# GNN kernel: in-degree sums split into column-tiled strips, with new scratch rows for the reciprocals and their stores to DRAM

A Trainium2 kernel in raw Bass, reviewed for correctness before it was run.

## The reference

~~~python
import numpy as np
import jax
import jax.numpy as jnp
def _softmax(x, axis=-1):
    return jax.nn.softmax(x, axis=axis)
def _gelu(x):
    return jax.nn.gelu(x, approximate=True)
def _silu(x):
    return jax.nn.silu(x)
def _sigmoid(x):
    return jax.nn.sigmoid(x)
def _layernorm(x, axis=-1, eps=1e-05):
    m = jnp.mean(x, axis=axis, keepdims=True)
    v = jnp.var(x, axis=axis, keepdims=True)
    return (x - m) / jnp.sqrt(v + eps)
def _scatter_add(tgt, idx, src, axis=0):
    return tgt.at[idx].add(src)
def _segment_sum(src, seg, n):
    return jax.ops.segment_sum(src, seg, n)
kernel_name = 'mk_gnn_resnorm_d2_gnn_r32_619fd0'
def setup_inputs(seed: int=0):
    np.random.seed(seed)
    _w = jnp.asarray
    def _rec_inputs():
        import jax
        import jax.numpy as jnp
        _gk = jax.random.key(seed)
        x = -0.000202 + 1 * jax.random.normal(jax.random.fold_in(_gk, 1), (3125, 128), jnp.float32)
        src = jax.random.randint(jax.random.fold_in(_gk, 2), (100000,), 0, 3125, jnp.int32)
        dst = jax.random.randint(jax.random.fold_in(_gk, 3), (100000,), 0, 3125, jnp.int32)
        _o = jnp.argsort(dst, stable=True)
        src = src[_o]
        dst = dst[_o]
        edge_weight = jax.random.uniform(jax.random.fold_in(_gk, 13), (100000,), jnp.float32, 0.0, 1)
        return (x, src, dst, edge_weight)
    x, src, dst, edge_weight = _rec_inputs()
    def _L0_gnn_setup():
        import jax, jax.numpy as jnp
        import numpy as np
        N_NODES = 50000
        N_EDGES = 25000
        HID = 128
        key = jax.random.key(seed)
        ks = jax.random.split(key, 10)
        s_msg = 1.0 / np.sqrt(2 * HID + 1)
        s_u1 = 1.0 / np.sqrt(2 * HID)
        s_u2 = 1.0 / np.sqrt(HID)
        return {'z': jax.random.normal(ks[0], (N_NODES, HID), dtype=jnp.float32), 'edge_weight': jax.random.uniform(ks[1], (N_EDGES,), dtype=jnp.float32), 'edge_src': jax.random.randint(ks[2], (N_EDGES,), 0, N_NODES), 'edge_dst': jax.random.randint(ks[3], (N_EDGES,), 0, N_NODES), 'Wm': jax.random.normal(ks[4], (2 * HID + 1, HID), dtype=jnp.float32) * s_msg, 'bm': jax.random.normal(ks[5], (HID,), dtype=jnp.float32) * s_msg, 'W1': jax.random.normal(ks[6], (2 * HID, HID), dtype=jnp.float32) * s_u1, 'b1': jax.random.normal(ks[7], (HID,), dtype=jnp.float32) * s_u1, 'W2': jax.random.normal(ks[8], (HID, HID), dtype=jnp.float32) * s_u2, 'b2': jax.random.normal(ks[9], (HID,), dtype=jnp.float32) * s_u2}
    _L0_gnn_all = _L0_gnn_setup()
    _L0_gnn_in = {k: v for k, v in _L0_gnn_all.items() if k in ('Wm', 'bm', 'W1', 'b1', 'W2', 'b2')}
    del _L0_gnn_all
    def _L1_gnn_setup():
        import jax, jax.numpy as jnp
        import numpy as np
        N_NODES = 50000
        N_EDGES = 25000
        IN_CH, HID_CH, OUT_CH = (128, 256, 128)
        def _glorot(key, shape):
            fan_in, fan_out = (shape[1], shape[0])
            lim = float(np.sqrt(6.0 / (fan_in + fan_out)))
            return jax.random.uniform(key, shape, jnp.float32, -lim, lim)
        def _sage_conv(x, src, dst, Wl, bl, Wr, n_nodes):
            msg = x[src]
            agg = jax.ops.segment_sum(msg, dst, num_segments=n_nodes)
            deg = jax.ops.segment_sum(jnp.ones((src.shape[0],), x.dtype), dst, num_segments=n_nodes)
            mean = agg / jnp.maximum(deg, 1.0)[:, None]
            return mean @ Wl.T + bl + x @ Wr.T
        key = jax.random.key(seed)
        ks = jax.random.split(key, 8)
        x = jax.random.normal(ks[0], (N_NODES, IN_CH), jnp.float32)
        edge_index = jax.random.randint(ks[1], (2, N_EDGES), 0, N_NODES, jnp.int64)
        return {'x': x, 'edge_index': edge_index, 'W1l': _glorot(ks[2], (HID_CH, IN_CH)), 'b1l': jnp.zeros((HID_CH,), jnp.float32), 'W1r': _glorot(ks[3], (HID_CH, IN_CH)), 'W2l': _glorot(ks[4], (OUT_CH, HID_CH)), 'b2l': jnp.zeros((OUT_CH,), jnp.float32), 'W2r': _glorot(ks[5], (OUT_CH, HID_CH))}
    _L1_gnn_all = _L1_gnn_setup()
    _L1_gnn_in = {k: v for k, v in _L1_gnn_all.items() if k in ('W1l', 'b1l', 'W1r', 'W2l', 'b2l', 'W2r')}
    del _L1_gnn_all
    return {'x': x, 'src': src, 'dst': dst, 'edge_weight': edge_weight, 'L0_gnn_Wm': _L0_gnn_in['Wm'], 'L0_gnn_bm': _L0_gnn_in['bm'], 'L0_gnn_W1': _L0_gnn_in['W1'], 'L0_gnn_b1': _L0_gnn_in['b1'], 'L0_gnn_W2': _L0_gnn_in['W2'], 'L0_gnn_b2': _L0_gnn_in['b2'], 'L1_gnn_W1l': _L1_gnn_in['W1l'], 'L1_gnn_b1l': _L1_gnn_in['b1l'], 'L1_gnn_W1r': _L1_gnn_in['W1r'], 'L1_gnn_W2l': _L1_gnn_in['W2l'], 'L1_gnn_b2l': _L1_gnn_in['b2l'], 'L1_gnn_W2r': _L1_gnn_in['W2r']}
def reference(x, src, dst, edge_weight, L0_gnn_Wm, L0_gnn_bm, L0_gnn_W1, L0_gnn_b1, L0_gnn_W2, L0_gnn_b2, L1_gnn_W1l, L1_gnn_b1l, L1_gnn_W1r, L1_gnn_W2l, L1_gnn_b2l, L1_gnn_W2r):
    import jax
    import jax.numpy as jnp
    def _L0_gnn_ref(z, edge_weight, edge_src, edge_dst, Wm, bm, W1, b1, W2, b2):
        import jax, jax.numpy as jnp
        import numpy as np
        N_NODES = 50000
        N_EDGES = 25000
        HID = 128
        n, H = z.shape
        Wd, Ws, ww = (Wm[:H], Wm[H:2 * H], Wm[2 * H])
        msgs = z[edge_dst] @ Wd + z[edge_src] @ Ws + edge_weight[:, None] * ww[None, :] + bm
        agg = jax.ops.segment_max(msgs, edge_dst, num_segments=n)
        deg = jax.ops.segment_sum(jnp.ones_like(edge_weight), edge_dst, num_segments=n)
        agg = jnp.where(deg[:, None] > 0, agg, jnp.zeros((), dtype=z.dtype))
        W1a, W1b = (W1[:H], W1[H:])
        hidden = jax.nn.relu(z @ W1a + agg @ W1b + b1)
        return hidden @ W2 + b2
    def _L1_gnn_ref(x, edge_index, W1l, b1l, W1r, W2l, b2l, W2r):
        import jax, jax.numpy as jnp
        import numpy as np
        N_NODES = 50000
        N_EDGES = 25000
        IN_CH, HID_CH, OUT_CH = (128, 256, 128)
        def _glorot(key, shape):
            fan_in, fan_out = (shape[1], shape[0])
            lim = float(np.sqrt(6.0 / (fan_in + fan_out)))
            return jax.random.uniform(key, shape, jnp.float32, -lim, lim)
        def _sage_conv(x, src, dst, Wl, bl, Wr, n_nodes):
            msg = x[src]
            agg = jax.ops.segment_sum(msg, dst, num_segments=n_nodes)
            deg = jax.ops.segment_sum(jnp.ones((src.shape[0],), x.dtype), dst, num_segments=n_nodes)
            mean = agg / jnp.maximum(deg, 1.0)[:, None]
            return mean @ Wl.T + bl + x @ Wr.T
        src, dst = (edge_index[0], edge_index[1])
        n = x.shape[0]
        h = _sage_conv(x, src, dst, W1l, b1l, W1r, n)
        h = jax.nn.relu(h)
        out = _sage_conv(h, src, dst, W2l, b2l, W2r, n)
        return out
    edge_index = jnp.stack([src, dst])
    x = _layernorm(x + _L0_gnn_ref(x, edge_weight, src, dst, L0_gnn_Wm, L0_gnn_bm, L0_gnn_W1, L0_gnn_b1, L0_gnn_W2, L0_gnn_b2), axis=-1)
    x = _layernorm(x + _L1_gnn_ref(x, edge_index, L1_gnn_W1l, L1_gnn_b1l, L1_gnn_W1r, L1_gnn_W2l, L1_gnn_b2l, L1_gnn_W2r), axis=-1)
    return x
_drawn_inputs = setup_inputs
def setup_inputs(seed=0):
    import zlib
    import numpy as np
    out = dict(_drawn_inputs(seed))
    spreads = {'L1_gnn_b1l': (0.0, 0.1), 'L1_gnn_b2l': (0.0, 0.1)}
    factors = {'edge_weight': 8.0}
    for name, (base, spread) in spreads.items():
        noise = np.random.default_rng([zlib.crc32(name.encode()), seed]).standard_normal(out[name].shape)
        drawn = base * np.exp(spread * noise) if base else spread * noise
        out[name] = jnp.asarray(drawn.astype(out[name].dtype))
    for name, factor in factors.items():
        out[name] = (out[name] * factor).astype(out[name].dtype)
    return out
~~~

## The kernel before

This version passed the check below.

Parts that the change does not touch are left out, as marked.

~~~python
import concourse.bass as bass
from concourse import mybir
from contextlib import ExitStack
P = 128
N = 3125
F = 128
HID2 = 256
E = 100000
NT = -(-N // P)
LASTN = N - (NT - 1) * P
SB = 256
NS = -(-E // SB)
LASTE = E - (NS - 1) * SB
NG = -(-NS // 2)
BB = -(-NS // P)
BLAST = NS - (BB - 1) * P
EW = 2 * NG * SB
W = 13
COLS = NT * W
AW = N + W
AWORDS = NT * AW // 2
HR = 4
GR = 4
RAW = 5
MR = 2
WR = 2
RC = 16
XG = 4
NX = -(-NT // XG)
NODST = 4095
BIG = 1.7e38
EPS = 1e-5
SLACK = 32
NBL = -(-N // 512)
LATE = NT - 3
ROWS = 4
LOAD = 8
STEP = -(-P // ROWS)
OWN = tuple(range(STEP + 6, NG - 2, STEP))
MERGED = 22 * P
ORDER = (0, 1, 2, 3, 4, 5, 6)
PAIRS = [(t, min(2, NT - t)) for j in ORDER for t in range(4 * j, min(4 * j + 4, NT), 2)]
PAIR_STARTS = [t for t, m in PAIRS]
SOURCES = [h for t, m in PAIRS for h in range(t, t + m)]
CHUNKS = ((0, 4), (4, 8), (8, 12), (12, 16), (16, 20), (20, 23), (23, NT))
MOST = 18
CR = 8
WIDE = 8
PICKS = ((17, 7), (28, 17), (37, 28), (48, 37), (60, 50), (80, 71), (93, 85))
PICKED = tuple(g for g, _ in PICKS)
CENTER = 1562
SPLITS = ((3, 0, 8), (4, 8, 16), (5, 16, 24), (5, 24, NT))
HOTS = 4
ROW = AW // 2
SPARE = 801
NODES = "a source node, which is below N"
STARTS = "a superbatch's first destination node, which is below N"
def size(t):
    return LASTN if t == NT - 1 else P
def last_group(t):
    return min(NG - 1, 8 * t + 9)
def turn(t):
    return NG if t == NT - 1 else last_group(t)
def span(j):
    return (512 * j, 512 * j + 512) if j < 5 else (2560, MERGED) if j == 5 else (MERGED, N)
def columns(j):
    return CHUNKS[j][0] * P, min(CHUNKS[j][1] * P, N)
def parts_of(j):
    t0, t1 = CHUNKS[j]
    whole = min(t1, NT - 1) - t0
    return [(t0, whole, P)] + ([(NT - 1, 1, LASTN)] if t1 == NT else [])
def plan():
    made = []
    for p in range(4):
        s = 32 * p + 38
        for q in range(p):
            made.append((s, p, 4 * q, 4 * q + 4, True))
            s += 2
        s = max(s, 32 * p + 49)
        for j in range(p + 1):
            made.append((s, j, 4 * p, 4 * p + 4, j == 0))
            s += 2
    for j in range(4):
        made.append((162 + j, j, 16, 18, j == 0))
    for q in range(4):
        made.append((166 + 2 * q, 4, 4 * q, 4 * q + 4, True))
    for j in range(4):
        made.append((177 + j, j, 18, 20, j == 0))
    made.append((181, 4, 16, 20, True))
    for n, q in enumerate((4, 0, 1, 2, 3)):
        made.append((183 + n, 5, 4 * q, 4 * q + 4, n > 0))
    for j in range(6):
        made.append((190 + j, j, 20, LATE, j == 0))
    return made
PIECES = plan()
LOADS = [c for c, p in enumerate(PIECES) if p[4]]
DEGREES = [(32 * p + 61 + i, p, 5 * i, 5 * i + 5) for p in range(4) for i in range(5)]
DEGREES += [(174, 4, 0, 8), (175, 4, 8, 16), (176, 4, 16, NT), (188, 5, 0, NT), (NG + 3, 6, 0, NT)]
DEGREE_SLOTS = [k for k, _, _, h1 in DEGREES if h1 == NT]
DRAIN = ((NG + 2, 0, 4), (NG + 5, 4, 8), (NG + 6, 8, 12), (NG + 8, 12, 18), (NG + 9, 18, LATE))
def landings(g):
    return sum(0 if i in PICKED else 4 - (i in OWN) for i in range(g % GR, g + 1, GR))
def hots(k):
    return [(i, h) for i, (g, a) in enumerate(PICKS) if a <= k < g
            for h in range(NT * (k - a) // (g - a), NT * (k - a + 1) // (g - a))]
def picked_before(k):
    return max([g for g in PICKED if g < k], default=-1)
def supers(g):
    return range(2 * g, min(2 * g + 2, NS))
def edges(g):
    return len(supers(g)) * SB
def gnn_kernel(nc, x, src, dst, w, Wm, bm, W1, b1, W2, b2, W1lT, b1l, W1rT, W2lT, b2l, W2rT, out):
    f32, i32, bf16, f16, f32r = mybir.dt.float32, mybir.dt.int32, mybir.dt.bfloat16, mybir.dt.float16, mybir.dt.float32r
    ALU, ACT = mybir.AluOpType, mybir.ActivationFunctionType
    def dram(name, shape, dt=f32):
        return nc.dram_tensor(name, shape, dt, kind="Internal").ap()
    zs_d = dram("zs_d", [NT * P, F])
    x1_d = dram("x1_d", [NT * P, F])
    r_d = dram("r_d", [NT * P, F])
    g_d = dram("g_d", [NT * P, F])
    parts_d = dram("parts_d", [NT * P, 3 * F], bf16)
    zr_d = dram("zr_d", [2 * P, NT * P])
    scale_d = dram("scale_d", [1, NT * P])
    mask_d = dram("mask_d", [1, EW + SB], bf16)
    wp_d = dram("wp_d", [9, EW], bf16)
# ... lines 126 to 128 left out
    with ctx:
        def sb(name, shape, dt=f32):
            return ctx.enter_context(nc.sbuf_tensor(name, shape, dt))
        def sem(name):
            return ctx.enter_context(nc.semaphore(name))
# ... lines 134 to 172 left out
        adj_at = -(-nc.sbuf_base // 32) * 32
        adj_w = sb("adj_w", [P, AWORDS])
        adj = adj_w[:, :].bitcast(bf16).rearrange("p (h n) -> p h n", n=AW)
        (xin, xT, zs_s, dst_i, src_i, w_s, dst_f, src_f, hi_i, hi_f, lo_f, rel, key_f, ends_f, key3_f, key2_f, res,
         wp_s, mask_s, io_i, num_i, num_f, dn_i, dn_f, bad, over, wd, wdT, ww_row, ww_res, ww_p, none_s, count_e, all_i) = carve(
            adj_w,
            (f32, NT, F), (f32, NT * P), (f32, NT, F),
            (i32, BB, SB), (i32, BB, SB), (f32, BB, SB), (f32, BB, SB), (f32, BB, SB), (i32, BB, SB), (f32, BB, SB),
# ... lines 181 to 183 left out
            (f32, F), (f32, F), (bf16, 3, F), (bf16, 2), (f32, BB), (i32, NT))
        high_at, low_at = ROW - 2 * F, ROW - F
        zs_raw = adj_w.rearrange("p (h n) -> p h n", n=ROW)[:, :, low_at:ROW]
        zs_r = [nc.alloc_sbuf_tensor_at(f"zs_r{n}", [P, (h1 - h0) * ROW], f32r, offset=adj_at + 4 * h0 * ROW)[:, :]
                .rearrange("p (h n) -> p h n", n=ROW) for n, (_, h0, h1) in enumerate(SPLITS)]
        zs_high = [z[:, :, high_at:low_at] for z in zs_r]
        zs_low = [z[:, :, low_at:ROW] for z in zs_r]
        def spare(row, n, lead=0):
            return slice(row * ROW + SPARE + lead, row * ROW + SPARE + lead + n)
        key_i = adj_w[:, spare(0, 512)].bitcast(i32)
        key_w = adj_w[:, spare(1, 512)]
        keys = [adj_w[:, spare(2, 256, 256 * i)].bitcast(f16) for i in range(2)]
        hot_b = [adj_w[:, spare(3 + i // 2, 256, 256 * (i % 2))].bitcast(bf16) for i in range(HOTS)]
        hot_r = [nc.alloc_sbuf_tensor_at(f"hot_r{i}", [P, 512], f32r, offset=adj_at + 32 * ((ROW * (5 + i) + SPARE) // 8))[:, :]
                 for i in range(HOTS)]
        AREA = 15776
        area_at = -(-nc.sbuf_base // 32) * 32
        area = sb("area", [P, AREA])
        (aggT, xr0, xTt, _, tmp, hT, pt, zr, xr1, edge,
         src_n, lo_n, key_n, key3_n, key2_n, gring, hot_l, hot_d, hot_x, S, St, mask, sel, i_key, i_hi, i_rel, quad, raw_w) = carve(
            area,
            (f32, AW), (f32, F), (f32, P), (bf16, P), (f32, P), (f32, P), (bf16, 3, F), (f32, 2, P), (f32, P), (bf16, WR, 512),
            (i32, 2, NS), (f32, 2, NS), (f32, 2, NS), (bf16, 2, 2 * NG), (bf16, NS + 1),
            (f32, GR * 4, F),
            (bf16, HR, 2, P), (bf16, HR, 2, COLS), (bf16, HR, NT + 1),
            (f32, 2, 512), (f32, 512), (bf16, MR, 512), (f32, 2, 2, 2, W),
            (f16, COLS + 1), (bf16, NT + 1), (bf16, W + 1), (bf16, 4, 3 * F), (f32, 1024))
        raw_l = raw_w.rearrange("p (a b) -> p a b", b=512)
        quads = quad, raw_w[:, 0:6 * F].bitcast(bf16).rearrange("p (a b) -> p a b", b=3 * F)
        own = raw_w[:, 6 * F:8 * F].rearrange("p (a f) -> p a f", f=F)
        ws = quad.rearrange("p a b -> p (a b)").bitcast(f32)[:, 0:F]
        def raw(g):
            return aggT[:, 512 * g:512 * g + 512] if g < 3 else raw_l[:, g - 3, :]
        wp9 = edge[0:9]
        d0_r = edge[64:65].bitcast(i32).rearrange("p a b -> p (a b)")
        own_r = edge[96:97].bitcast(i32)
        def scale_row(j):
            n = span(j)[1] - span(j)[0]
            if j < 5:
                return edge[32:33].bitcast(f32).rearrange("p a b -> p (a b)")[:, 0:n]
            at = 6 * F if j == 5 else 1024 - 349
            return raw_w[32:33, at:at + n]
        (_, x1_0, b2b, _, w1l, w2_0, gparts, late, zrT, hB, w2_1, sc_0, sc_1, x1_1) = carve(
            area,
            (f32, AW), (f32, 2, 2, F), (f32, F), (f32, 512), (f32, HID2), (f32, HID2),
            (bf16, NT, 3 * F), (bf16, NT - 20, 3 * F), (f32, 2, 512), (f32, 2, 2, 512), (f32, HID2), (f32, 512),
            (f32, 512), (f32, 2, 2, F))
        G_AT = AW + 5 * F + 512 + 2 * HID2
        RING_AT = G_AT + NT * 3 * F // 2
        def rounded(name, shape, at):
            return nc.alloc_sbuf_tensor_at(name, shape, f32r, offset=-(-(area_at + 4 * at) // 32) * 32)
        g_most = rounded("g_most", [P, MOST, 2, F], G_AT)
        g_few = rounded("g_few", [P, NT - MOST, 2, F], 0)
        counts = rounded("counts", [P, CR, 512], RING_AT)
        def g_of(h):
            n = SOURCES.index(h)
            return g_most[:, n] if n < MOST else g_few[:, n - MOST]
        def g_pair(n):
            t, m = PAIRS[n]
            at = SOURCES.index(t)
            return g_most[0:size(t), at:at + m] if at < MOST else g_few[0:size(t), at - MOST:at - MOST + m]
        w2lr, scT = (w2_0, w2_1), (sc_0, sc_1)
        def x1g(n):
            return (x1_0, x1_1)[n % 4 // 2][:, n % 2]
        def part(h):
            return gparts[:, h, :] if h < 20 else late[:, h - 20, :]
# ... lines 250 to 263 left out
        (q_idx, q_mask, q_wp, q_on, q_rows, q_S, q_carry, q_out, node_i, node, q_dst_i, q_dst, q_junk, q_acc, q_cnt, q_has, q_scl,
         q_end, q_e, q_x, q_xT, q_a, q_aT, q_h, q_y, q_o, q_r, q_wd, q_w1l, q_w2l, q_w2r, q_bm, q_b2l, q_one) = carve(
            adj_w,
            (i32, 2), (bf16, SB), (bf16, SB), (f32, SB), (f32, 2, F), (f32, SB), (f32, 1), (f32, 2, P), (i32, NT), (f32, NT),
            (i32, SB), (f32, SB), (f32, 2 * NT, SB), (f32, 2, NT), (f32, 2, NT), (f32, NT), (f32, NT),
            (i32, NT), (f32, F), (f32, F), (f32, P), (f32, F), (f32, P), (f32, 2, P), (f32, F), (f32, F), (f32, F),
            (f32, F), (f32, HID2), (f32, 2, F), (f32, 2, F), (f32, F), (f32, F), (f32, P))
        bank = [ctx.enter_context(nc.psum_tensor(f"bank{i}", [P, 512], f32)) for i in range(8)]
        T_BANK, S_BANK, L_BANK, A_BANK, M0, M1 = bank[0:2], bank[2], bank[3], bank[4:6], bank[6], bank[7]
        clean, consts, order = sem("clean"), sem("consts"), sem("order")
        l_x = [sem(f"l_x{i}") for i in range(4)]
# ... lines 275 to 319 left out
        IN, LANDED = 96, 32
        PE_RUN, ACT_RUN, DVE_RUN = 2 * NS, NS, 3 * NS + 1
        PE_TILE, ACT_TILE, DVE_TILE = (5, 3, 0), (4, 2, 1), (7, 2, 5)
        DVE_COUNT = 3 * NS + 5
# ... lines 324 to 344 left out
        SLOTS = NG + 5 + 17
# ... lines 346 to 357 left out
        LAST = len(CHUNKS)
        @block.sync
        def _(sp):
# ... lines 361 to 408 left out
                sp.dma_start(mask[:, i, 0:n], mask_d[0:1, 512 * g:512 * g + n].broadcast_to([P, n])).then_inc(l_mask[i], 16)
                if g >= WR:
                    sp.wait_ge(t_ps, g - WR + 1)
                sp.dma_start(wp9[:, g % WR, 0:n], wp_d[:, 512 * g:512 * g + n]).then_inc(l_wp[g % WR], 16)
            sp.wait_ge(mask_st, 16 * (BB + 1))
            sp.wait_ge(wp_st0, 48)
            load_edges(0)
            load_edges(1)
            sp.wait_ge(w_ready, 1)
            for c in range(1, BB):
                store_weights(c, wp_st)
            def usual():
                def load_quad(n, stored):
                    _, _, h0, h1, _ = PIECES[LOADS[n]]
                    if n >= 2:
                        sp.wait_ge(piece_ps, LOADS[n - 1])
                    sp.wait_ge(x1_st, 32 * stored)
                    sp.dma_start(quads[n % 2][:, 0:h1 - h0, :], tiled(parts_d, h0, h1 - h0)).then_inc(l_quad[n % 2], 16)
                def load_tile(t):
                    if t >= 2:
                        sp.wait_ge(y_sb, t - 1)
                    sp.dma_start(x_rows(t)[0:size(t), :], x[t * P:t * P + size(t), :]).then_inc(l_xr[t % 2], 16)
                def store_scale(j):
                    sp.wait_ge(scale_sb, j + 1)
                    sp.dma_start(scale_d[0:1, span(j)[0]:span(j)[1]], scale_row(j)).then_inc(scale_st, 16)
                def store_x1(t):
                    k = size(t)
                    sp.wait_ge(x1_sb, t + 1)
                    sp.dma_start(x1_d[t * P:t * P + k, :], hid(t)[0:k, :]).then_inc(x1_st, 16)
                    if t < NT - 2:
                        sp.wait_ge(parts_sb, t + 1)
                        sp.dma_start(parts_d[t * P:t * P + k, :], pt[0:k, :, :].rearrange("p a f -> p (a f)")).then_inc(x1_st, 16)
                def store_zr(t):
                    k = size(t)
                    sp.wait_ge(zr_sb, t + 1)
                    sp.dma_start(zr_d.rearrange("(a p) n -> p a n", p=P)[:, :, t * P:t * P + k], zr_of(t)[:, :, 0:k]).then_inc(zr_st, 16)
                nodes = []
                def own_rows(k):
                    for i, g in enumerate(OWN):
                        at = (4 * g + 3) * P
                        if k == g - STEP - 2:
                            if i >= 2:
                                sp.wait_ge(t_ps, OWN[i - 2] + 1)
                            sp.dma_start(own_r[:, i % 2, 0:P], src[at:at + P].rearrange("(o e) -> o e", o=1)).then_inc(l_own_r, 16)
                        for r in range(max(0, (k - g + STEP) * ROWS), min(P, (k - g + STEP + 1) * ROWS)):
                            if r == 0:
                                sp.wait_ge(l_own_r, 16 * (i + 1))
                            if r % LOAD == 0:
                                nodes[:] = nc.values_load_multi_w_load_instructions(
# ... lines 458 to 502 left out
                store_zr(NT - 3)
                sp.wait_ge(scale_st, 16 * 6)
                for tile, table in ((w1l[:, :], W1lT), (w2_0[:, 0:F], W2lT[0:P, :]), (w2_0[:, F:2 * F], W2rT[0:P, :]),
                                    (w2_1[:, 0:F], W2lT[P:2 * P, :]), (w2_1[:, F:2 * F], W2rT[P:2 * P, :])):
                    sp.dma_start(tile, table).then_inc(l_tail, 16)
                def load_scale(i):
# ... lines 509 to 511 left out
                    if j >= 5:
                        sp.wait_ge(scale_st, 16 * NBL)
                    sp.dma_start(scT[i % 2][:, 0:width(j)],
                                 scale_d[0:1, 512 * j:512 * j + width(j)].broadcast_to([P, width(j)])).then_inc(l_sc[i % 2], 16)
                def load_zr(i):
                    j = ORDER[i]
# ... lines 518 to 561 left out
                def load_scales(j):
                    a, b = columns(j)
                    if j >= 2:
                        sp.wait_ge(scaled, j - 1)
                    sp.dma_start(scT[j % 2][:, 0:b - a], scale_d[0:1, a:b].broadcast_to([P, b - a])).then_inc(l_s2[j % 2], 16)
                def load_rx(j):
                    if j >= 2:
# ... lines 569 to 659 left out
        def _(act):
# ... lines 661 to 700 left out
            def copy_raw(g):
                act.wait_ge(raw_ps, g + 1)
                nc.scalar.copy(raw(g), L_BANK[:, :]).then_inc(raw_sb, 1)
            copy_raw(0)
            for n, (u, tile) in enumerate(((0, lo_n), (1, lo_n), (0, key_n), (1, key_n), (0, key3_n), (1, key3_n))):
# ... lines 706 to 722 left out
            def usual():
# ... lines 724 to 805 left out
                def cast(u):
# ... lines 807 to 810 left out
                    else:
                        act.wait_ge(gr_ps, len(PAIRS))
                    nc.scalar.copy(counts[0:size(SOURCES[i]), u % CR, 0:b - a], adj[0:size(SOURCES[i]), SOURCES[i], a:b]).then_inc(cast_act, 1)
                def roots_of(j):
                    act.wait_ge(z_var, j + 1)
# ... lines 816 to 869 left out
        def _(pool):
# ... lines 871 to 893 left out
            def usual():
                for g in range(RAW, NG):
                    gathers(g)
                def cast(u):
# ... lines 898 to 903 left out
                    else:
                        pool.wait_ge(l1_ps, NBL)
                        pool.wait_ge(h1_pre, NBL)
                    nc.gpsimd.tensor_copy(counts[0:size(SOURCES[i]), u % CR, 0:b - a], adj[0:size(SOURCES[i]), SOURCES[i], a:b]).then_inc(cast_pool, 1)
                for u in range(LAST * NT):
                    if caster(u) == "pool":
# ... lines 910 to 942 left out
        def _(dve):
# ... lines 944 to 1019 left out
            nc.vector.scalar_tensor_tensor(bad[:, 5, :].unsqueeze(2), first, 2.0 * SLACK, num_f[:, :].unsqueeze(2), ALU.subtract, ALU.is_gt)
            link(nc.vector.tensor_scalar(over[0:1, 2:3], dst_f[0:1, 0, 0:1], 0.0, None, ALU.is_gt))
            nc.vector.tensor_tensor(bad[:, 4, :], bad[:, 0, :], count_e[:, :], ALU.is_gt)
            link(nc.vector.tensor_scalar(bad[:, 0, :], bad[:, 0, :], float(W - 1), None, ALU.is_gt))
            nc.vector.tensor_reduce(over[:, 0:1], bad[:, :, 0:BB - 1], mybir.AxisListType.XY, ALU.add)
            link(nc.vector.tensor_reduce(over[0:BLAST, 1:2], bad[0:BLAST, :, BB - 1:BB], mybir.AxisListType.XY, ALU.add))
            link(nc.vector.tensor_reduce(over[:, 3:4], over[:, 0:3], mybir.AxisListType.X, ALU.add))
            nc.vector.tensor_scalar(over[:, 3:4], over[:, 3:4], 1.0, None, ALU.min).then_inc(bad_ready, 1)
            dve.wait_ge(bad_ps, 1)
            nc.vector.tensor_copy(large[0:1, 0:1], bank[4][0:1, 0:1]).then_inc(large_ready, 1)
# ... lines 1030 to 1033 left out
            def usual():
                def one_hots(g):
                    for s in supers(g):
# ... lines 1037 to 1039 left out
                        for u in range(2):
                            nc.vector.tensor_scalar(hot_l[:, r, u, :], i_key[:, 0:P], lo_n[:, u, s:s + 1], None, ALU.is_equal)
                            nc.vector.tensor_scalar(hot_d[:, r, u, :], i_key[:, 0:COLS], key_n[:, u, s:s + 1], None, ALU.is_equal)
                        nc.vector.tensor_scalar(hot_x[:, r, 0:NT], i_hi[:, 0:NT], key2_n[:, s:s + 1], None, ALU.is_equal).then_inc(made, 1)
                def pick(g):
                    if g >= 2:
                        dve.wait_ge(ae_ps, 2 * (g - 1))
                    lasts = key3_n[:, :, 2 * g:2 * g + 2].unsqueeze(3).broadcast_to([P, 2, 2, W])
                    near = i_rel[:, 0:W].unsqueeze(1).unsqueeze(1).broadcast_to([P, 2, 2, W])
                    nc.vector.tensor_tensor(sel[:, g % 2, :, :, :], near, lasts, ALU.is_equal).then_inc(picked, 1)
                def scan(g):
                    n = edges(g)
                    dve.wait_ge(t_ps, g + 1)
                    dve.wait_ge(l_mask[g % MR], 16 * (g // MR + 1))
                    if g:
                        dve.wait_ge(scanned, g)
                    nc.vector.tensor_tensor_scan(S[:, g % 2, 0:n], mask[:, g % MR, 0:n], (L_BANK if g in PICKED else T_BANK[g % 2])[:, 0:n],
                                                 S[:, (g + 1) % 2, 511:512] if g else 0.0, ALU.min, ALU.max).then_inc(scanned, 1)
                def add_piece(c, j, first):
                    a, b = span(j)
                    acc, made_by = aggT[:, a:b], (bank[0] if j == 6 else L_BANK)
                    dve.wait_ge(piece_ps, c + 1)
                    if c:
                        dve.wait_ge(acc_sb, c)
                    if first:
                        nc.vector.tensor_copy(acc, made_by[:, 0:b - a]).then_inc(acc_sb, 1)
                    else:
                        nc.vector.tensor_tensor(acc, made_by[:, 0:b - a], acc, ALU.add).then_inc(acc_sb, 1)
                def degree_row(j):
                    dve.wait_ge(deg_ps, j + 1)
                    if j and j != 5:
                        dve.wait_ge(scale_st, 16 * j)
                    row = scale_row(j)
                    nc.vector.tensor_scalar(row, L_BANK[32:33, 0:span(j)[1] - span(j)[0]], 1.0, None, ALU.max).then_inc(deg_sb, 1)
                def scale_from(j):
                    dve.wait_ge(deg_sb, j + 1)
                    row = scale_row(j)
                    nc.vector.reciprocal(row, row).then_inc(scale_sb, 1)
                def hidden(t):
                    k = size(t)
                    dve.wait_ge(v_ps, t + 1)
                    if 0 < t < NT - 1:
                        dve.wait_ge(x1_st, 32 * t)
                        dve.wait_ge(parts_sb, t)
                        dve.wait_ge(x1T_sb, t)
                    nc.vector.tensor_scalar(hid(t)[:, 0:k], M0[:, 0:k], c0_c, 0.0, ALU.add, ALU.max).then_inc(hid_sb, 1)
                def stats(t):
                    k = size(t)
                    y = tmp[0:k, :]
                    dve.wait_ge(o_ps, t + 1)
                    if t:
                        dve.wait_ge(parts_sb, t)
                    nc.vector.tensor_tensor(y, M0[0:k, 2 * P:2 * P + F], x_rows(t)[0:k, :], ALU.add).then_inc(y_sb, 1)
                    dve.wait_ge(y_sb, t + 1)
                    link(nc.vector.tensor_tensor(y, y, b2_c[0:k, :], ALU.add))
                    link(nc.vector.bn_stats(st[0:k, 0, :], y))
                    nc.vector.bn_aggr(mv[0:k, 0, :], st[0:k, 0, :]).then_inc(var_sb, 1)
                def normed(t):
                    k = size(t)
                    dve.wait_ge(sd_sb, t + 1)
                    link(nc.vector.reciprocal(rs[0:k, 0:1], sd[0:k, 0:1]))
                    nc.vector.tensor_scalar(hid(t)[0:k, :], tmp[0:k, :], mv[0:k, 0, 0:1], rs[0:k, 0:1], ALU.subtract, ALU.mult).then_inc(x1_sb, 1)
                def three_parts(t):
# ... lines 1103 to 1115 left out
                def key_of(i):
                    dve.wait_ge(key_float, i + 1)
                    nc.vector.tensor_scalar(keys[i % 2], key_w, float(CENTER), None, ALU.subtract).then_inc(keyed, 1)
                def make_hot(i, h):
                    u = NT * i + h
                    dve.wait_ge(keyed, i + 1)
                    if u >= HOTS:
                        dve.wait_ge(hot_cast, u - HOTS + 1)
                    nc.vector.tensor_scalar(hot_b[u % HOTS], keys[i % 2], node_c[:, h:h + 1], None, ALU.is_equal).then_inc(hot_made, 1)
                for k in range(SLOTS):
                    if k < NG:
                        scan(k)
                    for c, s, j, h0, h1, _ in pieces(k, 1) + pieces(k):
                        if (s if j == 5 else s + (h1 - h0) // 2 - 1) == k:
                            add_piece(c, j, j not in [p[1] for p in PIECES[:c]])
                    if slots(k, 1) is not None:
                        pick(k - 1)
                        one_hots(k - 1)
# ... lines 1134 to 1186 left out
                def cast(u):
# ... lines 1188 to 1191 left out
                    else:
                        dve.wait_ge(gr_ps, len(PAIRS))
                    nc.vector.tensor_copy(counts[0:size(SOURCES[i]), u % CR, 0:b - a], adj[0:size(SOURCES[i]), SOURCES[i], a:b]).then_inc(cast_dve, 1)
                mean(0)
                for j in range(NBL + 1):
# ... lines 1197 to 1261 left out
            def general():
# ... lines 1263 to 1267 left out
                def run(q, i):
                    at = dve_at(q) + 1
                    dve.wait_ge(q_pe, i * 2 + (pe_at(q) + 1))
                    dve.wait_ge(q_dve, i * 3 + at)
                    nc.vector.tensor_scalar(q_on[:, :], q_mask[:, :], 0.0, None, ALU.is_gt).then_inc(q_dve, 1)
                    dve.wait_ge(q_dve, i * 3 + (at + 1))
                    m, op0, op1 = (q_mask, ALU.min, ALU.max) if q == 0 else (q_on, ALU.mult, ALU.add)
# ... lines 1275 to 1299 left out
                def normal(at, k, sums):
# ... lines 1301 to 1304 left out
                    dve.wait_ge(q_act, sums)
                    nc.vector.reciprocal(rs[0:k, 0:1], sd[0:k, 0:1]).then_inc(q_dve, 1)
                    dve.wait_ge(q_dve, at + 3)
                    nc.vector.tensor_scalar(q_o[0:k, :], q_y[0:k, :], mv[0:k, 0, 0:1], rs[0:k, 0:1], ALU.subtract, ALU.mult).then_inc(q_dve, 1)
# ... lines 1309 to 1317 left out
                dve.wait_ge(q_dve, at + 1)
                nc.vector.tensor_scalar(q_has[:, :], q_scl[:, :], 1.0, None, ALU.min).then_inc(q_dve, 1)
                dve.wait_ge(q_dve, at + 2)
                nc.vector.tensor_scalar(q_scl[:, :], q_scl[:, :], 1.0, None, ALU.max).then_inc(q_dve, 1)
                dve.wait_ge(q_dve, at + 3)
                nc.vector.reciprocal(q_scl[:, :], q_scl[:, :]).then_inc(q_dve, 1)
                dve.wait_ge(q_dve, at + 4)
                nc.vector.tensor_tensor(q_scl[:, :], q_scl[:, :], q_has[:, :], ALU.mult).then_inc(q_dve, 1)
                for t in range(NT):
# ... lines 1327 to 1331 left out
                    dve.wait_ge(q_dve, at + 1)
                    nc.vector.tensor_scalar(q_a[0:k, :], q_a[0:k, :], q_has[0:k, t:t + 1], None, ALU.mult).then_inc(q_dve, 1)
                    dve.wait_ge(q_pe, pe_now + 5)
                    nc.vector.tensor_tensor(q_y[0:k, :], bank[4][0:k, 0:F], q_x[0:k, :], ALU.add).then_inc(q_dve, 1)
# ... lines 1336 to 1339 left out
                for t in range(NT):
                    k, at, pe_now = size(t), dve_at(2) - NT * 2 + 2 * t, pe_at(1) + PE_RUN + 3 * t
                    dve.wait_ge(q_ends[1], 16 * t + 16)
                    dve.wait_ge(q_tile[1], 48 * t + 16)
                    nc.vector.tensor_scalar(q_a[0:k, :], q_e[0:k, :], q_scl[0:k, t:t + 1], None, ALU.mult).then_inc(q_dve, 1)
                    dve.wait_ge(q_pe, pe_now + 3)
                    nc.vector.tensor_copy(q_o[0:k, :], bank[4][0:k, 0:F])
# ... lines 1347 to 1357 left out
        def _(pe):
# ... lines 1359 to 1372 left out
            def sources(j):
# ... lines 1374 to 1379 left out
                last.then_inc(zs_ps, 1)
            def natural(n, rows, u):
                b = bank[(6, 7, 0, 1)[n % 4]]
                if n in (2, 3):
# ... lines 1384 to 1403 left out
            def rows_T(g):
                n, o = edges(g), T_BANK[g % 2]
                pe.wait_ge(l_wp[g % WR], 16 * (g // WR + 1))
                if g in PICKED:
                    nc.tensor.matmul(L_BANK[:, :], ww9[0:9, :], wp9[:, g % WR, 0:n], start=False, stop=True).then_inc(t_ps, 1)
                    return
                nc.tensor.matmul(o[:, 0:n], ww9[0:9, :], wp9[:, g % WR, 0:n], start=True, stop=False)
# ... lines 1411 to 1453 left out
            def usual():
# ... lines 1455 to 1460 left out
                def adjacent(g):
                    pe.wait_ge(made, supers(g)[-1] + 1)
                    for s in supers(g):
# ... lines 1464 to 1466 left out
                        for u in range(2):
                            last = nc.tensor.matmul(o[:, 0:COLS], hot_l[:, r, u, :], hot_d[:, r, u, :], start=u == 0,
                                                    stop=u == 1 and s == 0)
                        if s:
                            last = nc.tensor.matmul(o[:, 0:COLS].rearrange("p (h w) -> p h w", w=W)[:, :, 0], hot_l[:, q, 1, :],
                                                    hot_x[:, q, 0:NT], start=False, stop=True)
                    pe.wait_ge(st_sb, g + 1)
                    for s in supers(g):
                        o = A_BANK[s % 2]
                        for u in range(2):
                            b = s % 2 * 2 + u
                            last = nc.tensor.matmul(o[:, 384:384 + WIDE * W].rearrange("p (n w) -> p n w", w=W), St[:, b * P:(b + 1) * P],
                                                    sel[:, g % 2, u, s % 2, :].unsqueeze(1).broadcast_to([P, WIDE, W]),
                                                    start=u == 0, stop=u == 1)
                        last.then_inc(ae_ps, 1)
                def x_turned(t):
                    k = size(t)
                    pe.wait_ge(l_xr[t % 2], 16 * (t // 2 + 1))
                    if t:
                        pe.wait_ge(xr_sb, t)
                    if t >= 2:
                        pe.wait_ge(zr_sb, t - 1)
                    nc.tensor.transpose(M1[:, P:P + k], x_rows(t)[0:k, :], ident[0:k, 0:k]).then_inc(xr_ps, 1)
                def degree(j, h0, h1):
                    a, b = span(j)
                    if h0 == 0:
                        pe.wait_ge(scanned, picked_before(DEGREE_SLOTS[j] + 1) + 1)
                        pe.wait_ge(ae_sb, NS if j == 6 else supers(last_group(b // P - 1))[-1] + 1)
                        pe.wait_ge(acc_sb, len([p for p in PIECES if p[0] < DEGREE_SLOTS[j]]))
                    for h in range(h0, h1):
                        last = nc.tensor.matmul(L_BANK[:, 0:b - a], ones_b[:, :], adj[:, h, a:b], start=h == 0, stop=h == NT - 1)
                    if h1 == NT:
                        last.then_inc(deg_ps, 1)
                def values(t):
                    k = size(t)
                    pe.wait_ge(xr_sb, t + 1)
                    pe.wait_ge(ae_sb, supers(last_group(t))[-1] + 1)
                    if t:
                        pe.wait_ge(y_sb, t)
                        pe.wait_ge(x1T_sb, t - 1 if t == NT - 1 else t)
                    nc.tensor.matmul(M0[:, 0:k], wc[:, :], xTt[:, 0:k], start=True, stop=False)
                    nc.tensor.matmul(M0[:, 0:k], w1b[:, :], aggT[:, t * P:t * P + k], start=False, stop=True).then_inc(v_ps, 1)
                def outputs(t):
                    k = size(t)
                    pe.wait_ge(hid_sb, t + 1)
                    if t:
                        pe.wait_ge(y_sb, t)
                    nc.tensor.matmul(M0[0:k, 2 * P:2 * P + F], hid(t)[:, 0:k], w2[:, :], start=True, stop=True).then_inc(o_ps, 1)
                def x1_transposed(t):
                    k = size(t)
                    pe.wait_ge(x1_sb, t + 1)
                    pe.wait_ge(y_sb, min(t + 1, NT - 1) + (t >= NT - 2))
                    if t:
                        pe.wait_ge(x1T_sb, t)
                    nc.tensor.transpose(M0[:, 384:384 + k], hid(t)[0:k, :], ident[0:k, 0:k]).then_inc(x1_T, 1)
                def roots(t):
                    k = size(t)
                    pe.wait_ge(x1T_sb, t + 1)
                    pe.wait_ge(xr_sb, min(t + 2, NT))
                    if t:
                        pe.wait_ge(zr_sb, t)
                    for a in range(2):
                        last = nc.tensor.matmul(M1[:, (2 + a) * P:(2 + a) * P + k], w1r[:, a * P:(a + 1) * P], zr_of(t)[:, 0, 0:k], start=True, stop=True)
                    last.then_inc(zr_ps, 1)
                def products_of(o, a, b, h, row, start, stop):
                    k = size(h)
                    for i in range(3):
                        last = nc.tensor.matmul(o[:, 0:b - a], row[0:k, i * F:(i + 1) * F], adj[0:k, h, a:b],
                                                start=start and i == 0, stop=stop and i == 2)
                    return last
                def half_piece(c, j, h0, h1, at):
                    n = len([i for i in LOADS if i <= c]) - 1
                    if at == h0:
                        pe.wait_ge(l_quad[n % 2], 16 * (n // 2 + 1))
                        pe.wait_ge(scanned, picked_before(PIECES[c][0]) + 1)
                        pe.wait_ge(ae_sb, supers(last_group(span(j)[1] // P - 1))[-1] + 1)
                        if c:
                            pe.wait_ge(acc_sb, c)
                        rows = len([k for k in DEGREE_SLOTS if k < PIECES[c][0]])
                        if rows:
                            pe.wait_ge(deg_sb, rows)
                    for h in (at, at + 1):
                        last = products_of(L_BANK, *span(j), h, quads[n % 2][:, h - h0, :], h == h0, h == h1 - 1)
                    if at + 2 == h1:
                        last.then_inc(piece_ps, 1)
                def pick_rows(i, h):
                    u, n = NT * i + h, size(h)
                    if h == 0:
# ... lines 1555 to 1563 left out
                        if rows:
                            pe.wait_ge(deg_sb, rows)
                    pe.wait_ge(hot_cast, u + 1)
                    at = [b for b, (_, h0, h1) in enumerate(SPLITS) if h0 <= h < h1][0]
# ... lines 1568 to 1631 left out
                def hidden(i):
                    n = width(ORDER[i])
                    pe.wait_ge(l_tail, 80)
                    pe.wait_ge(deg_sb, NBL)
                    pe.wait_ge(mean_sb, i + 1)
                    if i:
# ... lines 1638 to 1742 left out
_INS = ["x", "src", "dst", "edge_weight", "L0_gnn_Wm", "L0_gnn_bm", "L0_gnn_W1", "L0_gnn_b1", "L0_gnn_W2", "L0_gnn_b2",
        "L1_gnn_W1l", "L1_gnn_b1l", "L1_gnn_W1r", "L1_gnn_W2l", "L1_gnn_b2l", "L1_gnn_W2r"]
_TRANSPOSED = ["L1_gnn_W1l", "L1_gnn_W1r", "L1_gnn_W2l", "L1_gnn_W2r"]
def kernel(**inputs):
# ... lines 1747 to 1752 left out
    for name in _INS:
# ... lines 1754 to 1756 left out
        args.append(nc.dram_tensor(f"in_{name}_dram", a.shape, _mybir.dt.from_np(a.dtype), kind="ExternalInput").ap())
    args.append(nc.dram_tensor("out_0_dram", (N, F), _mybir.dt.float32, kind="ExternalOutput").ap())
# ... lines 1759 to 1762 left out
~~~

## The change

The in-degree of each node is a ones-vector matmul over the adjacency counts, followed by a clamp and a reciprocal. The old form gave a 512-wide row on one partition, which kept VectorE and the store on a single lane. The change cuts each span into three or four strips, sends each strip to its own 32-column tile of the PE array and its own PSUM quadrant, and runs clamp and reciprocal on 128, 64 or 103 columns instead of 512, 256 or 309. The degree work of the first four spans takes three slots instead of five, and the results sit in idle parts of the adjacency buffer and of `raw_w` until they are stored.

~~~diff
--- before.py
+++ after.py
@@ -93,9 +93,9 @@
         made.append((190 + j, j, 20, LATE, j == 0))
     return made
 PIECES = plan()
 LOADS = [c for c, p in enumerate(PIECES) if p[4]]
-DEGREES = [(32 * p + 61 + i, p, 5 * i, 5 * i + 5) for p in range(4) for i in range(5)]
+DEGREES = [(32 * p + 61 + i, p, 9 * i, min(9 * i + 9, NT)) for p in range(4) for i in range(3)]
 DEGREES += [(174, 4, 0, 8), (175, 4, 8, 16), (176, 4, 16, NT), (188, 5, 0, NT), (NG + 3, 6, 0, NT)]
 DEGREE_SLOTS = [k for k, _, _, h1 in DEGREES if h1 == NT]
 DRAIN = ((NG + 2, 0, 4), (NG + 5, 4, 8), (NG + 6, 8, 12), (NG + 8, 12, 18), (NG + 9, 18, LATE))
 def landings(g):
@@ -216,14 +216,18 @@
             return aggT[:, 512 * g:512 * g + 512] if g < 3 else raw_l[:, g - 3, :]
         wp9 = edge[0:9]
         d0_r = edge[64:65].bitcast(i32).rearrange("p a b -> p (a b)")
         own_r = edge[96:97].bitcast(i32)
-        def scale_row(j):
-            n = span(j)[1] - span(j)[0]
-            if j < 5:
-                return edge[32:33].bitcast(f32).rearrange("p a b -> p (a b)")[:, 0:n]
-            at = 6 * F if j == 5 else 1024 - 349
-            return raw_w[32:33, at:at + n]
+        def strips(j):
+            a, b = span(j)
+            n = 3 if j == 6 else 4
+            return n, (b - a) // n
+        def degree_rows(j):
+            if j < 4:
+                at = 24 * ROW + (1185 if j < 3 else ROW - P)
+                return adj_w[:, at:at + P]
+            at = 6 * F if j == 5 else 7 * F
+            return raw_w[:, at:at + F]
         (_, x1_0, b2b, _, w1l, w2_0, gparts, late, zrT, hB, w2_1, sc_0, sc_1, x1_1) = carve(
             area,
             (f32, AW), (f32, 2, 2, F), (f32, F), (f32, 512), (f32, HID2), (f32, HID2),
             (bf16, NT, 3 * F), (bf16, NT - 20, 3 * F), (f32, 2, 512), (f32, 2, 2, 512), (f32, HID2), (f32, 512),
@@ -429,9 +433,11 @@
                         sp.wait_ge(y_sb, t - 1)
                     sp.dma_start(x_rows(t)[0:size(t), :], x[t * P:t * P + size(t), :]).then_inc(l_xr[t % 2], 16)
                 def store_scale(j):
                     sp.wait_ge(scale_sb, j + 1)
-                    sp.dma_start(scale_d[0:1, span(j)[0]:span(j)[1]], scale_row(j)).then_inc(scale_st, 16)
+                    n, w = strips(j)
+                    rows = degree_rows(j)[0:32 * n:32, 0:w]
+                    sp.dma_start(scale_d[0:1, span(j)[0]:span(j)[1]].rearrange("o (q c) -> (o q) c", c=w), rows).then_inc(scale_st, 16)
                 def store_x1(t):
                     k = size(t)
                     sp.wait_ge(x1_sb, t + 1)
                     sp.dma_start(x1_d[t * P:t * P + k, :], hid(t)[0:k, :]).then_inc(x1_st, 16)
@@ -1065,17 +1071,18 @@
                         nc.vector.tensor_copy(acc, made_by[:, 0:b - a]).then_inc(acc_sb, 1)
                     else:
                         nc.vector.tensor_tensor(acc, made_by[:, 0:b - a], acc, ALU.add).then_inc(acc_sb, 1)
                 def degree_row(j):
+                    n, w = strips(j)
                     dve.wait_ge(deg_ps, j + 1)
-                    if j and j != 5:
-                        dve.wait_ge(scale_st, 16 * j)
-                    row = scale_row(j)
-                    nc.vector.tensor_scalar(row, L_BANK[32:33, 0:span(j)[1] - span(j)[0]], 1.0, None, ALU.max).then_inc(deg_sb, 1)
+                    if j in (1, 2, 6):
+                        dve.wait_ge(scale_st, 16 * min(j, 5))
+                    nc.vector.tensor_scalar(degree_rows(j)[0:32 * n, 0:w], L_BANK[0:32 * n, 0:w], 1.0, None, ALU.max).then_inc(deg_sb, 1)
                 def scale_from(j):
+                    n, w = strips(j)
                     dve.wait_ge(deg_sb, j + 1)
-                    row = scale_row(j)
-                    nc.vector.reciprocal(row, row).then_inc(scale_sb, 1)
+                    rows = degree_rows(j)[0:32 * n, 0:w]
+                    nc.vector.reciprocal(rows, rows).then_inc(scale_sb, 1)
                 def hidden(t):
                     k = size(t)
                     dve.wait_ge(v_ps, t + 1)
                     if 0 < t < NT - 1:
@@ -1492,10 +1499,13 @@
                     if h0 == 0:
                         pe.wait_ge(scanned, picked_before(DEGREE_SLOTS[j] + 1) + 1)
                         pe.wait_ge(ae_sb, NS if j == 6 else supers(last_group(b // P - 1))[-1] + 1)
                         pe.wait_ge(acc_sb, len([p for p in PIECES if p[0] < DEGREE_SLOTS[j]]))
+                    n, w = strips(j)
                     for h in range(h0, h1):
-                        last = nc.tensor.matmul(L_BANK[:, 0:b - a], ones_b[:, :], adj[:, h, a:b], start=h == 0, stop=h == NT - 1)
+                        for q in range(n):
+                            last = nc.tensor.matmul(L_BANK[32 * q:32 * q + 32, 0:w], ones_b[:, 0:32], adj[:, h, a + w * q:a + w * q + w],
+                                                    start=h == 0, stop=h == NT - 1, tile_position=(0, 32 * q))
                     if h1 == NT:
                         last.then_inc(deg_ps, 1)
                 def values(t):
                     k = size(t)
~~~

## The check

The check is the build for the chip, then a run in the instruction-level simulator with its race detector on. The run must end, and the outputs must be finite and agree with the reference within bounds. The ways it can end:

A. it passes
B. a data race: two accesses to the same memory (SBUF, PSUM or DRAM) that nothing orders, a PSUM bank conflict among them
C. a semaphore race: a wait that different increments can meet, or an increment or clear that is not ordered with a wait and can change what the wait sees
D. deadlock or hang: instructions wait on each other for ever, whether the build finds the cycle, the simulator stops, or the run times out
E. NaN or inf turns up in an output or on the way
F. wrong values: finite, but they differ from the reference by more than the check allows
G. a read of memory that was never written or still holds another tile's data, or an access out of bounds
H. the build refuses the kernel: no space, an operand or instruction that the hardware rules do not allow, or a check of the builder such as low-precision accumulation
I. the chip stops the program with an error

## The review, before the run

**Shapes.** `strips(j)` gives 4×128 for j<5, 4×64 for j=5 (2560..2816) and 3×103 for j=6 (2816..3125). All divide exactly. Partition 32q holds columns a+wq onward, and the store reads `[0:32 * n:32, 0:w]` into `(o q) c`, so the order in `scale_d` is unchanged. The partition step of 32 on a DMA operand and the merge of a size-1 `o` are small build risks.

**PSUM.** The strips start at partitions 0/32/64/96 with matching `tile_position`. The Trainium skill's page "PSUM — Partial Sum Buffer" puts the zero region at bank × written quadrants, so `start=h == 0` in one strip does not clear another's bits. All 32 rows of each quadrant are written, so `L_BANK[0:32 * n, 0:w]` reads no unwritten bytes. The last matmul carries `deg_ps`. Safe.

**Slots.** The h ranges are 0–9, 9–18 and 18–25. `DEGREE_SLOTS` becomes 63, 95, 127, 159, 176, 188, 199. No piece starts in the freed slots: the neighbours are 49/70, 83/102, 117/134 and 151/162. The `acc_sb`, `deg_sb` and `picked_before` counts are unchanged. Safe.

**Scratch in `raw_w`.** j=4 and j=6 use 7F:8F (`own[1]`, last consumed at group 134). j=5 uses 6F:7F (`own[0]`, last consumed at 166). DVE has passed `t_ps` for those groups before it writes. Both lie beyond `x1_1`, which ends near offset 675. Safe in placement.

**Scratch in `adj_w`, the least trusted place.** ROW is 1569. For j<3 the scratch is words 1185..1313 of row 24, which are bf16 columns 2370..2626 of `adj[:, 24]`. For j=3 it is words 1441..1569, columns 2882..3138. Earlier users are clear: the `spare` rows stop at row 8, and `zs_low` of h=24 is last used for pick 93.

These bytes are later overwritten by the adjacency evacuation, which writes W=13 columns at each superbatch's first destination. With 32 edges per node, column 2358 is reached near edge 75,456, superbatch 294, group 147. Column 2870 is reached near group 179.

DVE's writes precede that evacuation through `made` → `adjacent` → `ae_ps`. The store DMA also reads the bytes, and its end is known through `scale_st`. The waits are now `if j in (1, 2, 6)`: 16 before row 1, 32 before row 2, and nothing more until row 6 at about slot 199.

- Through `scale_st`, the j=2 store (after slot 127) needs 48 before group 147, and no visible line waits for it.
- Through `scale_st`, the j=3 store needs 64 before about group 179, and nothing visible waits for it either.
- SP's `wait_ge(scale_st, 16 * 6)` comes after the slot work and guards the `w1l`/`w2_0` loads.

The old row lived on partition 32 of `edge`, which nothing else overwrote before that wait of 96, so the evacuation needed no such edge. Later mask loads on the SP queue do not supply it by their place in the queue alone. The skill's page "DMA: Bandwidth & Descriptors" says completion is not FIFO per issuing engine and only the full semaphore count proves a transfer done. In wall time the store finishes many slots earlier, so the values should be right, but no happens-before edge through `scale_st` is visible. One could exist in the unseen ACT or SP lines.

**Semaphore count.** Row 6 waits for `16 * min(j, 5)` = 80, although the j=5 store may already be issued. Stores 2 to 5 are not ordered among themselves, so 80 can be met by five of six stores without j=4's, whose bytes row 6 overwrites. The old wait was 96, the total issued by then. This is a second suspect, but it acts around slot 199, after the adjacency conflict.

**Numerics and deadlock.** The sums, clamp and reciprocal are the same. The waits only became weaker or moved along with their slots. No new cycle is visible.

Chances: A 24%, B 48%, C 17%, D 2%, E 1%, F 2%, G 1%, H 4%, I 1%.

Forecast: B

## The result

The version failed with a semaphore race.

~~~text
SemaphoreRace: DVE (I-23110) waits for semaphore $190 scale_st >= 80, which can be met by SP (I-4896) (incremented it to 48), SP (I-5985) (incremented it to 64), SP (I-6203) (incremented it to 80) and also by SP (I-5985) (incremented it to 64), SP (I-6203) (incremented it to 80), SP (I-6283) (incremented it to 96): on hardware the wait may pass after either.
~~~

## The repair

A later version passed the same check. Against the failing version:

~~~diff
--- before.py
+++ after.py
@@ -1069,19 +1069,19 @@
                         dve.wait_ge(acc_sb, c)
                     if first:
                         nc.vector.tensor_copy(acc, made_by[:, 0:b - a]).then_inc(acc_sb, 1)
                     else:
                         nc.vector.tensor_tensor(acc, made_by[:, 0:b - a], acc, ALU.add).then_inc(acc_sb, 1)
                 def degree_row(j):
                     n, w = strips(j)
                     dve.wait_ge(deg_ps, j + 1)
                     if j in (1, 2, 6):
-                        dve.wait_ge(scale_st, 16 * min(j, 5))
+                        dve.wait_ge(scale_st, 16 * j)
                     nc.vector.tensor_scalar(degree_rows(j)[0:32 * n, 0:w], L_BANK[0:32 * n, 0:w], 1.0, None, ALU.max).then_inc(deg_sb, 1)
                 def scale_from(j):
                     n, w = strips(j)
                     dve.wait_ge(deg_sb, j + 1)
                     rows = degree_rows(j)[0:32 * n, 0:w]
                     nc.vector.reciprocal(rows, rows).then_inc(scale_sb, 1)
                 def hidden(t):
                     k = size(t)
                     dve.wait_ge(v_ps, t + 1)
~~~

## Why

The fault is the wait in `degree_row`: `dve.wait_ge(scale_st, 16 * min(j, 5))`, under `if j in (1, 2, 6):`. For j=1 and j=2 it asks for 16 and 32. Only j=6 gives 16 × 5 = 80, so the tool's DVE (I-23110) is the wait in front of row 6.

Each `store_scale(j)` adds 16 to `scale_st` once `scale_sb` has reached j+1. Counting in steps of 16, the increments to 48, 64, 80 and 96 are the third to sixth stores. In ascending order of j, these are the stores of rows 2, 3, 4 and 5. The calls stand in left-out lines, but the values fit that order.

**What is fixed by the time of row 6.** DVE waited for 16 before row 1, when only store 0 could have been issued. It waited for 32 before row 2, when only stores 0 and 1 could have been. Those two waits each have one way to be met. Rows 3 and 4 no longer wait on `scale_st`, and row 5 did not before either. The old line, `if j and j != 5:` with `16 * j`, had waits of 48 and 64 before rows 3 and 4.

**What is open.** For the check, the increments of stores 2 to 5 are therefore not ordered among themselves. Row 5 (slot 188) comes before row 6 (its matmuls in slot NG + 3 = 199), so store 5 can already be issued. Store 6 cannot, because it needs `scale_sb` at 7, which follows row 6. The largest count possible at the wait is 6 × 16 = 96, and the wait asks for 80. That is 32 plus any three of four unordered stores.

The tool prints two such sets: the stores ending at 48, 64 and 80, or those ending at 64, 80 and 96. Both contain the store that raised the count to 80. The same sum also admits stores 2, 3 and 5, a set the tool does not print.

**What is at stake.** `degree_rows` gives j=4 and j=6 the same place, `raw_w` from `7 * F`. Row 6 must not write there until store 4 has read it, and 80 does not prove that.

**The repair** has one line, `16 * j`. Rows 1 and 2 keep 16 and 32. Row 6 now waits for 96, which is everything that can have been issued, so only all six stores together can meet it. Store 4 is then finished before DVE overwrites its bytes. This cures the fault rather than hiding it, and it restores the value the old line had for j=6. It adds no deadlock: the version before the change waited for the same 96 in front of row 6 and passed, and the repaired version ran to its end.

The strips, `tile_position`, the three-slot degree groups and the scratch in row 24 of `adj_w` are unchanged in the repair, and the check accepted them. None of them is the fault, though the new places are what let the waits before rows 3 and 4 be dropped.

The passing run alone does not show which line orders the reads by stores 2 and 3 before the later adjacency writes into row 24. The passing run shows only that the check had no objection.

## On a chip

Not here, by the page and the code. By the Trainium skill's page "DMA: Bandwidth & Descriptors", a DMA issued from SP uses a number of engines that divides both sides' slowest dimension, here 4 rows, and the sequencer adds the remaining 12 or more at once; 32 + 4 × 12 = 80, so the count 80 alone does not show that store 4 has landed. But before row 6 DVE has waited in `scan` for mask loads that SP issued after store 4 and that use all 16 engines, and by the same page their increments land only after every earlier write of those engines, so store 4 has landed by then. Row 4 ends at slot 176 and row 6's matmuls come at 199, so many such mask loads lie between; this rests on the slot numbers in the code and was not run.

## The review in hindsight

The review named the cause and chose another letter. Under "Semaphore count" it wrote that "80 can be met by five of six stores without j=4's, whose bytes row 6 overwrites", and that the old wait was 96. That is the fault, worked out from printed lines.

The step that went wrong is the ranking: "This is a second suspect, but it acts around slot 199, after the adjacency conflict." This ranked the adjacency conflict first by time, although it was not established. Its own basis was that "no visible line waits for it", with the concession that an order could exist "in the unseen ACT or SP lines". The repaired version leaves row 24 of `adj_w` as it was and passes, so the check saw no conflict there.

The two suspects differed in strength. For the semaphore, the printed lines give both sides: at most 96 issued, 80 asked for, and no `scale_st` wait in rows 3 to 5. That meets the definition of a semaphore race unless a left-out wait orders those stores or already covers them. The review gave it 17% against 48%.

The checks of shapes, PSUM quadrants, slot numbers and `raw_w` placement were borne out.

## What to carry to other kernels

When a change drops intermediate waits on a DMA semaphore, recount each wait that remains: add up every increment that can have been issued by then, and compare it with the value asked for. If the sum is larger and the transfers are not ordered among themselves, the wait does not say which of them landed. Wait for the total of everything that can have been issued by then, or give each transfer in flight its own semaphore. A suspicion closed by arithmetic on printed lines outranks one that rests on an order merely not being visible.
